# A change to a kernel

A Trainium2 kernel in Tile. Each change is traced through the code before it is run; then its result is given, and at the end why.

## The kernel

This version passes the check below.

~~~python
import math
from contextlib import ExitStack
import concourse.bass as bass
import concourse.tile as tile
from concourse import mybir
from concourse.masks import make_identity
from concourse._compat import with_exitstack
F32 = mybir.dt.float32
I32 = mybir.dt.int32
AF = mybir.ActivationFunctionType
ALU = mybir.AluOpType
AX = mybir.AxisListType
PSUM = bass.MemoryType.PSUM
P = 128
D = 256
NH = 16
HD = 16
BLK = 16
FF = 704
HF = FF // 2
HC = [(0, 128), (128, 128), (256, 96)]
HP = 384
LN_EPS = 1e-5
EXP_BITS = 0x7F800000
MAGIC = 1.5 * 2.0**22
BELOW = 1.0 - 2.0**-21
def blocks(ap, n=BLK):
    return ap.rearrange("p (g e) -> p g e", e=n)
def over_blocks(ap, n=BLK):
    return ap.unsqueeze(2).to_broadcast([ap.shape[0], ap.shape[1], n])
@with_exitstack
def kernel_body(
    ctx: ExitStack,
    tc: tile.TileContext,
    x: bass.AP,
    a_wqT: bass.AP,
    a_wkT: bass.AP,
    a_wvT: bass.AP,
    a_wq: bass.AP,
    a_wk: bass.AP,
    a_bq: bass.AP,
    a_bk: bass.AP,
    a_bv: bass.AP,
    a_mapT: bass.AP,
    b_wqT: bass.AP,
    b_wkT: bass.AP,
    b_wvT: bass.AP,
    b_wwT: bass.AP,
    b_wrT: bass.AP,
    b_woT: bass.AP,
    b_bq: bass.AP,
    b_bk: bass.AP,
    b_bv: bass.AP,
    b_bw: bass.AP,
    b_br: bass.AP,
    b_bo: bass.AP,
    w_gate: bass.AP,
    w_up: bass.AP,
    w_down: bass.AP,
    out: bass.AP,
):
    nc = tc.nc
    S, NB, _ = x.shape
    NJ = NB // P
    GT = S * P
    KC = D // P
    NV = D + 2 * NH
    wp = ctx.enter_context(tc.tile_pool(name="w", bufs=1))
    xp = ctx.enter_context(tc.tile_pool(name="x", bufs=8))
    small = ctx.enter_context(tc.tile_pool(name="small", bufs=4))
    fp = ctx.enter_context(tc.tile_pool(name="f", bufs=2))
    ps = ctx.enter_context(tc.tile_pool(name="ps", bufs=2, space=PSUM))
    def one(shape, name, pool=wp, dtype=F32):
        return pool.tile(shape, dtype, tag=name, name=name)
    def ps_mm(name):
        return ps.tile([P, 512], F32, tag="mm", name=name, bufs=4)
    def ps_tp(name):
        return ps.tile([P, 512], F32, tag="tp", name=name, bufs=2)
    def ps_side(name):
        return ps.tile([P, 512], F32, tag="side", name=name, bufs=2)
    def group_tile(name):
        return fp.tile([P, S, D], F32, tag="tok", name=name, bufs=4)
    def turned_tile(name):
        return fp.tile([P, KC, GT], F32, tag="turned", name=name, bufs=6)
    ident = one([P, P], "ident")
    make_identity(nc, ident)
    nhalf = one([P, S], "nhalf")
    nc.gpsimd.memset(nhalf, -0.5)
    xj = {}
    def load_x(j, name):
        xj[j] = xp.tile([P, S, D], F32, tag="x", name=f"{name}{j}")
        nc.sync.dma_start(
            xj[j], x[:, j * P : (j + 1) * P, :].rearrange("s p d -> p s d")
        )
    def load_wT(dst, src):
        nc.scalar.dma_start(dst, src.rearrange("(c p) n -> p c n", p=P))
    def load_row(dst, src):
        nc.scalar.dma_start(dst, src.unsqueeze(0).to_broadcast([P, src.shape[0]]))
    wgT = one([P, KC, FF], "wgT")
    wuT = one([P, KC, FF], "wuT")
    wdT = one([P, 6, D], "wdT")
    wvz = one([P, KC, 2 * D], "wvz")
    bvz = one([P, 2 * D], "bvz")
    wqkB = one([P, KC, 2 * D], "wqkB")
    wvgB = one([P, KC, NV], "wvgB")
    woB = one([P, KC, D], "woB")
    bqkB = one([P, 2 * D], "bqkB")
    bvgB = one([P, NV], "bvgB")
    boB = one([P, D], "boB")
    lb = one([P, 1], "lb")
    hqs = [one([P, 2, HP], f"hq{i}", fp) for i in range(3)]
    for hq in hqs:
        nc.gpsimd.memset(hq[:, :, HF:], 0.0)
    norms = {}
    def new_norm(key, pool=small, bufs=6):
        kw = dict(bufs=bufs) if pool is small else {}
        tag = "" if pool is small else f"{key[0]}{key[1]}"
        mv = pool.tile([P, S, 2], F32, tag="mv" + tag, name=f"mv_{key[0]}{key[1]}", **kw)
        rstd = pool.tile([P, S], F32, tag="rstd" + tag, name=f"rstd_{key[0]}{key[1]}", **kw)
        norms[key] = mv, rstd
    def take_stats(key, xs, s):
        bn = small.tile([P, 6], F32, tag="bn", name=f"bn_{key[0]}{key[1]}_{s}")
        nc.vector.bn_stats(bn, xs)
        nc.vector.bn_aggr(norms[key][0][:, s, :], bn)
    def take_rstd(key):
        mv, y = norms[key]
        v = small.tile([P, S], F32, tag="vare", name=f"vare_{key[0]}{key[1]}")
        t = small.tile([P, S], F32, tag="newt", name=f"newt_{key[0]}{key[1]}")
        nc.gpsimd.tensor_scalar(v, mv[:, :, 1], 1.0, LN_EPS, ALU.mult, ALU.add)
        nc.gpsimd.tensor_tensor(y, v, nhalf, ALU.pow)
        nc.gpsimd.tensor_mul(t, y, y)
        nc.gpsimd.tensor_mul(t, t, v)
        nc.gpsimd.tensor_scalar(t, t, -0.5, 1.5, ALU.mult, ALU.add)
        nc.gpsimd.tensor_mul(y, y, t)
    def normalize(dst, key, j):
        mv, rstd = norms[key]
        for s in range(S):
            nc.vector.tensor_scalar(
                dst[:, s, :],
                xj[j][:, s, :],
                mv[:, s, 0:1],
                rstd[:, s : s + 1],
                ALU.subtract,
                ALU.mult,
            )
    def transpose_group(dst, src, name):
        for c in range(KC):
            tp = ps_tp(f"{name}_{c}")
            for s in range(S):
                nc.tensor.transpose(
                    tp[:, s * P : (s + 1) * P], src[:, s, c * P : (c + 1) * P], ident
                )
            nc.scalar.copy(dst[:, c, :], tp)
    def quantize(pool, src, dst, p, n, name, wide=1024):
        g = n // BLK
        amax = pool.tile([P, wide // BLK], F32, tag="amax", name=f"amax_{name}")[:p, :g]
        sc = pool.tile([P, wide // BLK], F32, tag="sc", name=f"sc_{name}")[:p, :g]
        rs = pool.tile([P, wide // BLK], F32, tag="rs", name=f"rs_{name}")[:p, :g]
        a = pool.tile([P, wide], F32, tag="qa", name=f"qa_{name}")[:p, :n]
        m = pool.tile([P, wide], F32, tag="qm", name=f"qm_{name}")[:p, :n]
        nc.vector.tensor_reduce(
            amax, blocks(src), AX.X, ALU.max, apply_absolute_value=True
        )
        nc.vector.tensor_scalar(sc, amax, 1.0 / 6.0, 1e-12, ALU.mult, ALU.max)
        nc.vector.reciprocal(rs, sc)
        nc.vector.scalar_tensor_tensor(
            blocks(a), blocks(src), BELOW, over_blocks(rs), ALU.mult, ALU.mult
        )
        nc.vector.tensor_scalar(
            m.bitcast(I32), a.bitcast(I32), EXP_BITS, None, ALU.bitwise_and
        )
        nc.vector.tensor_scalar(m, m, 1.0, MAGIC, ALU.max, ALU.mult)
        nc.vector.tensor_add(a, a, m)
        nc.vector.tensor_sub(a, a, m)
        scb = over_blocks(sc)
        a = blocks(a)
        if len(dst.shape) == 4:
            a = a.rearrange("p (h g) e -> p h g e", h=dst.shape[1])
            scb = scb.rearrange("p (h g) e -> p h g e", h=dst.shape[1])
        nc.gpsimd.tensor_mul(dst, a, scb)
    def prepare_ffn(pool):
        R = FF // 8
        for w, wT, name in ((w_gate, wgT, "g"), (w_up, wuT, "u")):
            for i in range(4):
                raw = pool.tile([P, FF], F32, tag="wraw", name=f"w{name}{i}")[:R, : 2 * D]
                nc.gpsimd.dma_start(
                    raw.rearrange("p (t k) -> p t k", t=2),
                    w[2 * R * i : 2 * R * (i + 1), :].rearrange("(t p) k -> p t k", p=R),
                )
                wq = pool.tile([P, FF], F32, tag="wq", name=f"wq{name}{i}")[:R, : 2 * D]
                quantize(fp, raw, blocks(wq), R, 2 * D, f"w{name}{i}")
                tp = ps_tp(f"tpw{name}{i}")
                for c in range(KC):
                    for t in range(2):
                        nc.tensor.transpose(
                            tp[:, (2 * c + t) * R : (2 * c + t + 1) * R],
                            wq[:, t * D + c * P : t * D + (c + 1) * P],
                            ident[:R, :R],
                        )
                nc.scalar.copy(
                    wT[:, :, 2 * R * i : 2 * R * (i + 1)],
                    tp[:, : 4 * R].rearrange("p (c n) -> p c n", c=2),
                )
        for i in range(2):
            raw = pool.tile([P, FF], F32, tag="wraw", name=f"wd{i}")
            nc.gpsimd.dma_start(raw, w_down[i * P : (i + 1) * P, :])
            wq = pool.tile([P, FF], F32, tag="wq", name=f"wqd{i}")
            quantize(fp, raw, blocks(wq), P, FF, f"wd{i}")
            for h in range(2):
                tp = ps_tp(f"tpwd{i}{h}")
                for c, (at, n) in enumerate(HC):
                    nc.tensor.transpose(
                        tp[:n, c * P : (c + 1) * P],
                        wq[:, h * HF + at : h * HF + at + n],
                        ident,
                    )
                nc.scalar.copy(
                    wdT[:, 3 * h : 3 * h + 2, i * P : (i + 1) * P],
                    tp[:, : 2 * P].rearrange("p (c n) -> p c n", c=2),
                )
                n = HC[2][1]
                nc.scalar.copy(
                    wdT[:n, 3 * h + 2, i * P : (i + 1) * P], tp[:n, 2 * P : 3 * P]
                )
    def attention_a_sums():
        with tc.tile_pool(name="a1", bufs=1) as ap1:
            wqkA = one([P, KC, 2 * D], "wqkA", ap1)
            for j in range(NJ):
                load_x(j, "xa")
                if j == 0:
                    load_wT(wqkA[:, :, :D], a_wqT)
                    load_wT(wqkA[:, :, D:], a_wkT)
            bcol = one([P, 4], "bcol", ap1)
            nc.scalar.dma_start(bcol[:, 0:2], a_bq.rearrange("(c p) -> p c", p=P))
            nc.scalar.dma_start(bcol[:, 2:4], a_bk.rearrange("(c p) -> p c", p=P))
            wnat = one([P, 2, KC, D], "wnat", ap1)
            load_wT(wnat[:, 0], a_wq)
            load_wT(wnat[:, 1], a_wk)
            mapT = one([P, KC, P], "mapT", ap1)
            nc.gpsimd.memset(mapT, 0.0)
            for h in range(NH):
                o = (h % 8) * HD
                nc.gpsimd.dma_start(mapT[o : o + HD, h // 8, o : o + HD], a_mapT[h])
            load_wT(wvz[:, :, :D], a_wvT)
            load_row(bvz[:, :D], a_bv)
            load_wT(wqkB[:, :, :D], b_wqT)
            load_wT(wqkB[:, :, D:], b_wkT)
            load_wT(wvgB[:, :, :D], b_wvT)
            load_wT(wvgB[:, :, D : D + NH], b_wwT)
            load_wT(wvgB[:, :, D + NH :], b_wrT)
            load_wT(woB, b_woT)
            load_row(bqkB[:, :D], b_bq)
            load_row(bqkB[:, D:], b_bk)
            load_row(bvgB[:, :D], b_bv)
            load_row(bvgB[:, D : D + NH], b_bw)
            load_row(bvgB[:, D + NH :], b_br)
            load_row(boB, b_bo)
            ones = one([P, P], "ones", ap1)
            nc.gpsimd.memset(ones, 1.0)
            grow = one([P, 2 * D], "grow", ap1)
            load_row(grow[:, :D], a_bq)
            load_row(grow[:, D:], a_bk)
            xna = [one([P, S, D + 1], f"xna{i}", ap1) for i in range(2)]
            for t in xna:
                nc.gpsimd.memset(t[:, :, D:], 1.0)
            gram = [ps_side(f"gram{c}") for c in range(KC)]
            for j in range(NJ):
                new_norm(("a", j), wp)
                for s in range(S):
                    take_stats(("a", j), xj[j][:, s, :], s)
                take_rstd(("a", j))
                xn = xna[j % 2]
                normalize(xn[:, :, :D], ("a", j), j)
                for s in range(S):
                    edge = dict(start=(j + s == 0), stop=(j == NJ - 1 and s == S - 1))
                    for c in range(KC):
                        nc.tensor.matmul(
                            gram[c][:, : D + 1 - c * P],
                            xn[:, s, c * P : (c + 1) * P],
                            xn[:, s, c * P :],
                            **edge,
                        )
            prepare_ffn(ap1)
            g00 = one([P, P], "g00", ap1)
            nc.vector.tensor_copy(g00, gram[0][:, :P])
            g01 = one([P, P], "g01", ap1)
            nc.vector.tensor_scalar_mul(g01, gram[0][:, P:D], 2.0)
            g11 = one([P, P], "g11", ap1)
            nc.vector.tensor_copy(g11, gram[1][:, :P])
            sums = one([P, KC], "sums", ap1)
            nc.vector.tensor_scalar_mul(sums[:, 0:1], gram[0][:, D : D + 1], 2.0)
            nc.vector.tensor_scalar_mul(sums[:, 1:2], gram[1][:, P : P + 1], 2.0)
            prod = one([P, KC, 2 * D], "prod", ap1)
            for c in range(KC):
                mm = ps_mm(f"gw{c}")
                if c == 0:
                    nc.tensor.matmul(mm, g00, wqkA[:, 0, :], start=True, stop=True)
                else:
                    nc.tensor.matmul(mm, g01, wqkA[:, 0, :], start=True, stop=False)
                    nc.tensor.matmul(mm, g11, wqkA[:, 1, :], start=False, stop=True)
                nc.vector.scalar_tensor_tensor(
                    prod[:, c, :], grow, sums[:, c : c + 1], mm, ALU.mult, ALU.add
                )
            nc.vector.tensor_mul(prod, prod, wqkA)
            part = one([P, 2], "part", ap1)
            nc.vector.tensor_reduce(
                part, prod.rearrange("p c (t m) -> p t c m", t=2), AX.XY, ALU.add
            )
            tot = ps_mm("tot")
            nc.tensor.matmul(tot[:, 0:2], ones, part, start=True, stop=True)
            nc.vector.tensor_mul(grow, grow, grow)
            ssq = one([P, 2], "ssq", ap1)
            nc.vector.tensor_reduce(
                ssq, grow.rearrange("p (t m) -> p t m", t=2), AX.X, ALU.add
            )
            nc.vector.scalar_tensor_tensor(
                ssq, ssq, float(NJ * S * P), tot[:, 0:2], ALU.mult, ALU.add
            )
            rn = one([P, 2], "rn", ap1)
            nc.scalar.activation(rn, ssq, AF.Sqrt)
            nc.vector.reciprocal(rn, rn)
            nc.vector.tensor_mul(ssq, ssq, rn)
            nc.vector.tensor_mul(ssq, ssq, rn)
            nc.vector.tensor_reduce(lb, ssq, AX.X, ALU.add)
            nc.vector.tensor_scalar(
                lb, lb, -0.5, -math.log(HD), ALU.mult, ALU.add
            )
            bmat = one([P, 4, P], "bmat", ap1)
            nc.vector.tensor_copy(bmat, bcol.unsqueeze(2).to_broadcast([P, 4, P]))
            def fold(dst, lhs):
                for t in range(2):
                    mm = ps_mm(f"fold{t}")
                    for c in range(KC):
                        nc.tensor.matmul(
                            mm[:, c * P : (c + 1) * P],
                            lhs(t, c),
                            mapT[:, c, :],
                            start=True,
                            stop=True,
                        )
                    if t == 0:
                        nc.vector.tensor_scalar_mul(dst, mm[:, :D], rn[:, 0:1])
                    else:
                        nc.vector.scalar_tensor_tensor(
                            dst, mm[:, :D], rn[:, 1:2], dst, ALU.mult, ALU.add
                        )
            for e in range(KC):
                fold(wvz[:, e, D:], lambda t, c: wnat[:, t, c, e * P : (e + 1) * P])
            fold(bvz[:, D:], lambda t, c: bmat[:, 2 * t + c, :])
    def attention_a(j):
        xnT = turned_tile(f"xnT{j}")
        def begin():
            load_x(j, "x")
            xn = group_tile(f"xnA{j}")
            normalize(xn, ("a", j), j)
            transpose_group(xnT, xn, f"tpA{j}")
            new_norm(("f1", j))
        def half(h):
            vz = fp.tile([P, 2, 2 * D], F32, tag="vz", name=f"vz{j}_{h}")
            for i in range(2):
                s = 2 * h + i
                mm = ps_side(f"vzp{j}_{s}")
                for c in range(KC):
                    nc.tensor.matmul(
                        mm,
                        xnT[:, c, s * P : (s + 1) * P],
                        wvz[:, c, :],
                        start=(c == 0),
                        stop=(c == KC - 1),
                    )
                nc.vector.tensor_add(vz[:, i, :], mm, bvz)
            e = fp.tile([P, 2, D], F32, tag="e", name=f"e{j}_{h}")
            nc.scalar.activation(e, vz[:, :, D:], AF.Exp, bias=lb)
            st = small.tile([P, 2 * NH], F32, tag="st", name=f"st{j}_{h}")
            nc.vector.tensor_reduce(
                st, e.rearrange("p i (n m) -> p (i n) m", m=HD), AX.X, ALU.add
            )
            rst = small.tile([P, 2 * NH], F32, tag="rst", name=f"rst{j}_{h}")
            nc.vector.reciprocal(rst, st)
            def by_head(ap):
                return ap.rearrange("p i (n m) -> p i n m", m=HD)
            def heads(ap):
                return over_blocks(ap).rearrange("p (i n) m -> p i n m", i=2)
            nc.gpsimd.tensor_mul(by_head(e), by_head(vz[:, :, :D]), heads(st))
            nc.gpsimd.tensor_mul(by_head(e), by_head(e), heads(rst))
            xs = xj[j][:, 2 * h : 2 * h + 2, :]
            nc.vector.tensor_add(xs, xs, e)
            for i in range(2):
                take_stats(("f1", j), xj[j][:, 2 * h + i, :], 2 * h + i)
        return [begin, lambda: half(0), lambda: half(1)]
    xqT = {}
    def ffn_in(k, j):
        key = (f"f{k}", j)
        def begin():
            take_rstd(key)
            xn = group_tile(f"xn{k}_{j}")
            normalize(xn, key, j)
            xq = group_tile(f"xq{k}_{j}")
            quantize(
                fp,
                xn.rearrange("p s d -> p (s d)"),
                blocks(xq.rearrange("p s d -> p (s d)")),
                P,
                S * D,
                f"x{k}_{j}",
            )
            xqT[key] = turned_tile(f"xqT{k}_{j}")
            transpose_group(xqT[key], xq, f"tpF{k}_{j}")
            if k == 1:
                new_norm(("b", j))
        return [begin]
    n_hidden = [0]
    def ffn(k, j, s):
        key = (f"f{k}", j)
        tag = f"{k}_{j}_{s}"
        hq = hqs[n_hidden[0] % 3]
        n_hidden[0] += 1
        h = fp.tile([P, FF], F32, tag="h", name=f"h{tag}")
        for half in range(2):
            cols = slice(half * HF, (half + 1) * HF)
            g = ps_mm(f"g{tag}_{half}")
            u = ps_mm(f"u{tag}_{half}")
            for c in range(KC):
                lhs = xqT[key][:, c, s * P : (s + 1) * P]
                edge = dict(start=(c == 0), stop=(c == KC - 1))
                nc.tensor.matmul(g[:, :HF], lhs, wgT[:, c, cols], **edge)
                nc.tensor.matmul(u[:, :HF], lhs, wuT[:, c, cols], **edge)
            sil = fp.tile([P, HF], F32, tag="sil", name=f"sil{tag}_{half}")
            nc.scalar.activation(sil, g[:, :HF], AF.Silu)
            nc.vector.tensor_mul(h[:, cols], sil, u[:, :HF])
        quantize(
            fp,
            h,
            hq[:, :, :HF].rearrange("p h (g e) -> p h g e", e=BLK),
            P,
            FF,
            f"h{tag}",
        )
        def project_out():
            hqT = fp.tile([P, 6, P], F32, tag="hqT", name=f"hqT{tag}")
            for half in range(2):
                tp = ps_tp(f"tph{tag}_{half}")
                for c in range(3):
                    nc.tensor.transpose(
                        tp[:, c * P : (c + 1) * P],
                        hq[:, half, c * P : (c + 1) * P],
                        ident,
                    )
                nc.scalar.copy(
                    hqT[:, 3 * half : 3 * half + 3, :],
                    tp[:, :HP].rearrange("p (c n) -> p c n", c=3),
                )
            o = ps_side(f"o{tag}")
            for i in range(6):
                n = HC[i % 3][1]
                nc.tensor.matmul(
                    o[:, :D], hqT[:n, i, :], wdT[:n, i, :], start=(i == 0), stop=(i == 5)
                )
            xs = xj[j][:, s, :]
            nc.vector.tensor_add(xs, xs, o[:, :D])
            if k == 2:
                nc.sync.dma_start(out[s, j * P : (j + 1) * P, :], xs)
            else:
                take_stats(("b", j), xs, s)
        return project_out
    def attention_b(j):
        key = ("b", j)
        xT = {}
        def begin():
            take_rstd(key)
            xn = group_tile(f"xnB{j}")
            normalize(xn, key, j)
            nc.gpsimd.tensor_add(
                xj[j], xj[j], boB.unsqueeze(1).to_broadcast([P, S, D])
            )
            xT[0] = turned_tile(f"xTB{j}")
            transpose_group(xT[0], xn, f"tpB{j}")
            xT["qk"] = bp.tile([P, S, 2 * D], F32, tag="qk", name=f"qk{j}", bufs=1)
            xT["vg"] = bp.tile([P, S, NV], F32, tag="vg", name=f"vg{j}")
            new_norm(("f2", j))
        def project_in(s):
            a, b = ps_side(f"qkp{j}_{s}"), ps_side(f"vgp{j}_{s}")
            for m, w in ((a, wqkB), (b[:, :NV], wvgB)):
                for c in range(KC):
                    nc.tensor.matmul(
                        m,
                        xT[0][:, c, s * P : (s + 1) * P],
                        w[:, c, :],
                        start=(c == 0),
                        stop=(c == KC - 1),
                    )
            nc.vector.tensor_add(xT["qk"][:, s, :], a, bqkB)
            nc.vector.tensor_add(xT["vg"][:, s, :], b[:, :NV], bvgB)
        def norms_and_gates():
            q2 = xT["qk"].rearrange("p s f -> p (s f)")
            n2 = S * 2 * NH
            ss = bp.tile([P, n2], F32, tag="ss", name=f"ss{j}")
            for i in range(2):
                half = slice(i * S * D, (i + 1) * S * D)
                sq = bp.tile([P, S * D], F32, tag="pp", name=f"sqB{j}_{i}", bufs=3)
                nc.scalar.activation(sq, q2[:, half], AF.Square)
                nc.vector.tensor_reduce(
                    ss[:, i * n2 // 2 : (i + 1) * n2 // 2], blocks(sq), AX.X, ALU.add
                )
            nc.vector.tensor_scalar_max(ss, ss, 1e-24)
            rn = bp.tile([P, n2], F32, tag="rnB", name=f"rnB{j}")
            nc.scalar.activation(rn, ss, AF.Sqrt)
            nc.vector.reciprocal(rn, rn)
            nc.gpsimd.tensor_mul(blocks(q2), blocks(q2), over_blocks(rn))
            xT["gate"] = bp.tile([P, S, 2 * NH], F32, tag="gate", name=f"gate{j}")
            nc.scalar.activation(xT["gate"], xT["vg"][:, :, D:], AF.Sigmoid)
            xT["sc"] = bp.tile([P, S, S * NH], F32, tag="scB", name=f"scB{j}")
            xT["ob"] = group_tile(f"ob{j}")
        def scores(s):
            qk, sc, gate = xT["qk"], xT["sc"], xT["gate"]
            pr = bp.tile([P, S, D], F32, tag="pp", name=f"pr{j}_{s}", bufs=3)
            nc.vector.tensor_mul(
                pr, qk[:, s : s + 1, :D].to_broadcast([P, S, D]), qk[:, :, D:]
            )
            nc.vector.tensor_reduce(
                sc[:, s, :], pr.rearrange("p s (n e) -> p (s n) e", e=HD), AX.X, ALU.add
            )
            scs = sc[:, s, :].rearrange("p (t n) -> p t n", n=NH)
            nc.gpsimd.tensor_mul(scs, scs, gate[:, :, :NH])
            nc.gpsimd.tensor_mul(
                scs, scs, gate[:, s : s + 1, NH:].to_broadcast([P, S, NH])
            )
        def mix(s):
            pv = bp.tile([P, S, D], F32, tag="pp", name=f"pv{j}_{s}", bufs=3)
            nc.gpsimd.tensor_mul(
                pv.rearrange("p t (n e) -> p t n e", e=HD),
                xT["vg"][:, :, :D].rearrange("p t (n e) -> p t n e", e=HD),
                over_blocks(xT["sc"][:, s, :]).rearrange("p (t n) e -> p t n e", n=NH),
            )
            nc.vector.tensor_reduce(
                xT["ob"][:, s, :], pv.rearrange("p t f -> p f t"), AX.X, ALU.add
            )
        def project_out():
            oT = turned_tile(f"oT{j}")
            transpose_group(oT, xT["ob"], f"tpO{j}")
            for s in range(S):
                o = ps_side(f"oB{j}_{s}")
                for c in range(KC):
                    nc.tensor.matmul(
                        o[:, :D],
                        oT[:, c, s * P : (s + 1) * P],
                        woB[:, c, :],
                        start=(c == 0),
                        stop=(c == KC - 1),
                    )
                xs = xj[j][:, s, :]
                nc.vector.tensor_add(xs, xs, o[:, :D])
                take_stats(("f2", j), xs, s)
        return [
            begin,
            *(lambda s=s: project_in(s) for s in range(S)),
            norms_and_gates,
            *(lambda s=s: scores(s) for s in range(S)),
            *(lambda s=s: mix(s) for s in range(S)),
            project_out,
        ]
    pending = []
    attention_a_sums()
    bp = ctx.enter_context(tc.tile_pool(name="b", bufs=2))
    for j in range(-2, NJ + 3):
        sides = []
        for stage, i in (
            (attention_a, j + 2),
            (lambda i: ffn_in(1, i), j + 1),
            (lambda i: ffn_in(2, i), j - 2),
            (attention_b, j - 1),
        ):
            if 0 <= i < NJ:
                sides.append(stage(i))
        tiles = [
            (k, i, s)
            for s in range(S)
            for k, i in ((1, j), (2, j - 3))
            if 0 <= i < NJ
        ]
        pieces = [
            (n / len(side), piece) for side in sides for n, piece in enumerate(side)
        ]
        pieces.sort(key=lambda p: p[0])
        for t, tile_of in enumerate(tiles):
            rest = ffn(*tile_of)
            if pending:
                pending.pop()()
            pending.append(rest)
            while pieces and pieces[0][0] * len(tiles) <= t:
                pieces.pop(0)[1]()
        for _, piece in pieces:
            piece()
    pending.pop()()
_A, _B, _F = "L0_attn_a_", "L0_attn_b_", "L0_ffn_"
_INS = [
    (_A + "x", (0, 1, 2)),
    (_A + "Wq", (1, 0)),
    (_A + "Wk", (1, 0)),
    (_A + "Wv", (1, 0)),
    (_A + "Wq", (0, 1)),
    (_A + "Wk", (0, 1)),
    (_A + "bq", (0,)),
    (_A + "bk", (0,)),
    (_A + "bv", (0,)),
    (_A + "weights", (0, 2, 1)),
    (_B + "Wq_w", (1, 0)),
    (_B + "Wk_w", (1, 0)),
    (_B + "Wv_w", (1, 0)),
    (_B + "Ww_w", (1, 0)),
    (_B + "Wr_w", (1, 0)),
    (_B + "Wo_w", (1, 0)),
    (_B + "Wq_b", (0,)),
    (_B + "Wk_b", (0,)),
    (_B + "Wv_b", (0,)),
    (_B + "Ww_b", (0,)),
    (_B + "Wr_b", (0,)),
    (_B + "Wo_b", (0,)),
    (_F + "w_gate", (0, 1)),
    (_F + "w_up", (0, 1)),
    (_F + "w_down", (0, 1)),
]
def kernel(**inputs):
    import numpy as _np
    import concourse.bacc as _bacc
    import concourse.tile as _tile
    from concourse import mybir as _mybir
    from concourse.bass_utils import run_bass_kernel_spmd as _run
    nc = _bacc.Bacc("TRN2", target_bir_lowering=False, num_devices=1)
    arrays, args = {}, []
    for i, (name, axes) in enumerate(_INS):
        a = _np.ascontiguousarray(_np.transpose(_np.asarray(inputs[name]), axes))
        key = f"in_{i}_{name}_dram"
        arrays[key] = a
        args.append(
            nc.dram_tensor(key, a.shape, _mybir.dt.from_np(a.dtype), kind="ExternalInput").ap()
        )
    shape = _np.shape(inputs["L0_attn_a_x"])
    args.append(nc.dram_tensor("out_0_dram", shape, F32, kind="ExternalOutput").ap())
    with _tile.TileContext(nc) as tc:
        kernel_body(tc, *args)
    r = _run(nc, [arrays], core_ids=[0])
    return r.results[0]["out_0_dram"]
~~~

## The check

Each version is built for the chip and then run in the instruction-level simulator with its race detector on. The run must end, and the outputs must be finite and agree with the reference within bounds. A version can fail by a data race, a semaphore race, a deadlock, NaN or inf, wrong values, a read of memory that it has not written, or a refusal by the build. The simulator fills memory that was never written with NaN and refuses most reads of bytes that still belong to an earlier tile. Tile gives a tile its slot at its first write; tiles of one tag take their slots in the order in which the code first writes them, while other ready work may be reordered; a deadlock over slots is found when the kernel is built.

## Change 1, to the kernel above

~~~diff
--- before.py
+++ after.py
@@ -6,7 +6,7 @@
 from concourse.masks import make_identity
 from concourse._compat import with_exitstack
 F32 = mybir.dt.float32
-I32 = mybir.dt.int32
+BF16 = mybir.dt.bfloat16
 AF = mybir.ActivationFunctionType
 ALU = mybir.AluOpType
 AX = mybir.AxisListType
@@ -18,11 +18,11 @@
 BLK = 16
 FF = 704
 HF = FF // 2
-HC = [(0, 128), (128, 128), (256, 96)]
-HP = 384
+FB = FF // BLK
+HC = [(i * 128, min(128, FF - i * 128)) for i in range(6)]
 LN_EPS = 1e-5
-EXP_BITS = 0x7F800000
-MAGIC = 1.5 * 2.0**22
+UP = 2.0**22
+FLOOR = 2.0**22 + 2.0
 BELOW = 1.0 - 2.0**-21
 def blocks(ap, n=BLK):
     return ap.rearrange("p (g e) -> p g e", e=n)
@@ -76,14 +76,18 @@
         return ps.tile([P, 512], F32, tag="mm", name=name, bufs=4)
     def ps_tp(name):
         return ps.tile([P, 512], F32, tag="tp", name=name, bufs=2)
+    def ps_grid(name, n):
+        return ps.tile([P, n], BF16, tag="tp", name=name, bufs=2)
     def ps_side(name):
         return ps.tile([P, 512], F32, tag="side", name=name, bufs=2)
     def group_tile(name):
-        return fp.tile([P, S, D], F32, tag="tok", name=name, bufs=4)
+        return fp.tile([P, S, D], F32, tag="tok", name=name, bufs=3)
     def turned_tile(name):
         return fp.tile([P, KC, GT], F32, tag="turned", name=name, bufs=6)
     ident = one([P, P], "ident")
     make_identity(nc, ident)
+    ident16 = one([P, P], "ident16", dtype=BF16)
+    nc.vector.tensor_copy(ident16, ident)
     nhalf = one([P, S], "nhalf")
     nc.gpsimd.memset(nhalf, -0.5)
     xj = {}
@@ -108,9 +112,6 @@
     bvgB = one([P, NV], "bvgB")
     boB = one([P, D], "boB")
     lb = one([P, 1], "lb")
-    hqs = [one([P, 2, HP], f"hq{i}", fp) for i in range(3)]
-    for hq in hqs:
-        nc.gpsimd.memset(hq[:, :, HF:], 0.0)
     norms = {}
     def new_norm(key, pool=small, bufs=6):
         kw = dict(bufs=bufs) if pool is small else {}
@@ -151,33 +152,35 @@
                     tp[:, s * P : (s + 1) * P], src[:, s, c * P : (c + 1) * P], ident
                 )
             nc.scalar.copy(dst[:, c, :], tp)
-    def quantize(pool, src, dst, p, n, name, wide=1024):
+    def to_blocks(src, p, n, name, wide):
         g = n // BLK
-        amax = pool.tile([P, wide // BLK], F32, tag="amax", name=f"amax_{name}")[:p, :g]
-        sc = pool.tile([P, wide // BLK], F32, tag="sc", name=f"sc_{name}")[:p, :g]
-        rs = pool.tile([P, wide // BLK], F32, tag="rs", name=f"rs_{name}")[:p, :g]
-        a = pool.tile([P, wide], F32, tag="qa", name=f"qa_{name}")[:p, :n]
-        m = pool.tile([P, wide], F32, tag="qm", name=f"qm_{name}")[:p, :n]
+        tag = f"{wide}"
+        amax = fp.tile([P, wide // BLK], F32, tag="amax" + tag, name=f"amax_{name}")[:p, :g]
+        sc = fp.tile([P, wide // BLK], F32, tag="sc" + tag, name=f"sc_{name}")[:p, :g]
+        rs = fp.tile([P, wide // BLK], F32, tag="rs" + tag, name=f"rs_{name}")[:p, :g]
+        a = fp.tile([P, wide], F32, tag="qa" + tag, name=f"qa_{name}")[:p, :n]
+        m = fp.tile([P, wide], BF16, tag="qm" + tag, name=f"qm_{name}")[:p, :n]
         nc.vector.tensor_reduce(
             amax, blocks(src), AX.X, ALU.max, apply_absolute_value=True
         )
         nc.vector.tensor_scalar(sc, amax, 1.0 / 6.0, 1e-12, ALU.mult, ALU.max)
         nc.vector.reciprocal(rs, sc)
         nc.vector.scalar_tensor_tensor(
-            blocks(a), blocks(src), BELOW, over_blocks(rs), ALU.mult, ALU.mult
+            blocks(a), blocks(src), -BELOW, over_blocks(rs), ALU.mult, ALU.mult
         )
-        nc.vector.tensor_scalar(
-            m.bitcast(I32), a.bitcast(I32), EXP_BITS, None, ALU.bitwise_and
+        nc.scalar.activation(m, a, AF.Abs, scale=UP)
+        return sc, a, m
+    def to_grid(dst, a, m):
+        nc.vector.scalar_tensor_tensor(a, m, FLOOR, a, ALU.max, ALU.add)
+        nc.vector.scalar_tensor_tensor(dst, m, FLOOR, a, ALU.max, ALU.subtract)
+    def quantize(src, dst, p, n, name):
+        sc, a, m = to_blocks(src, p, n, name, 1024)
+        to_grid(a, a, m)
+        nc.gpsimd.tensor_mul(blocks(dst), blocks(a), over_blocks(sc))
+    def spread(dst, src):
+        nc.sync.dma_start(
+            dst, src.unsqueeze(1).to_broadcast([src.shape[0], BLK, src.shape[1]])
         )
-        nc.vector.tensor_scalar(m, m, 1.0, MAGIC, ALU.max, ALU.mult)
-        nc.vector.tensor_add(a, a, m)
-        nc.vector.tensor_sub(a, a, m)
-        scb = over_blocks(sc)
-        a = blocks(a)
-        if len(dst.shape) == 4:
-            a = a.rearrange("p (h g) e -> p h g e", h=dst.shape[1])
-            scb = scb.rearrange("p (h g) e -> p h g e", h=dst.shape[1])
-        nc.gpsimd.tensor_mul(dst, a, scb)
     def prepare_ffn(pool):
         R = FF // 8
         for w, wT, name in ((w_gate, wgT, "g"), (w_up, wuT, "u")):
@@ -188,7 +191,7 @@
                     w[2 * R * i : 2 * R * (i + 1), :].rearrange("(t p) k -> p t k", p=R),
                 )
                 wq = pool.tile([P, FF], F32, tag="wq", name=f"wq{name}{i}")[:R, : 2 * D]
-                quantize(fp, raw, blocks(wq), R, 2 * D, f"w{name}{i}")
+                quantize(raw, wq, R, 2 * D, f"w{name}{i}")
                 tp = ps_tp(f"tpw{name}{i}")
                 for c in range(KC):
                     for t in range(2):
@@ -205,23 +208,21 @@
             raw = pool.tile([P, FF], F32, tag="wraw", name=f"wd{i}")
             nc.gpsimd.dma_start(raw, w_down[i * P : (i + 1) * P, :])
             wq = pool.tile([P, FF], F32, tag="wq", name=f"wqd{i}")
-            quantize(fp, raw, blocks(wq), P, FF, f"wd{i}")
+            quantize(raw, wq, P, FF, f"wd{i}")
             for h in range(2):
                 tp = ps_tp(f"tpwd{i}{h}")
-                for c, (at, n) in enumerate(HC):
+                for c in range(3):
+                    at, n = HC[3 * h + c]
                     nc.tensor.transpose(
-                        tp[:n, c * P : (c + 1) * P],
-                        wq[:, h * HF + at : h * HF + at + n],
-                        ident,
+                        tp[:n, c * P : (c + 1) * P], wq[:, at : at + n], ident
                     )
+                full = 3 - h
                 nc.scalar.copy(
-                    wdT[:, 3 * h : 3 * h + 2, i * P : (i + 1) * P],
-                    tp[:, : 2 * P].rearrange("p (c n) -> p c n", c=2),
-                )
-                n = HC[2][1]
-                nc.scalar.copy(
-                    wdT[:n, 3 * h + 2, i * P : (i + 1) * P], tp[:n, 2 * P : 3 * P]
-                )
+                    wdT[:, 3 * h : 3 * h + full, i * P : (i + 1) * P],
+                    tp[:, : full * P].rearrange("p (c n) -> p c n", c=full),
+                )
+            n = HC[5][1]
+            nc.scalar.copy(wdT[:n, 5, i * P : (i + 1) * P], tp[:n, 2 * P : 3 * P])
     def attention_a_sums():
         with tc.tile_pool(name="a1", bufs=1) as ap1:
             wqkA = one([P, KC, 2 * D], "wqkA", ap1)
@@ -391,68 +392,90 @@
     xqT = {}
     def ffn_in(k, j):
         key = (f"f{k}", j)
+        got = {}
         def begin():
             take_rstd(key)
             xn = group_tile(f"xn{k}_{j}")
             normalize(xn, key, j)
-            xq = group_tile(f"xq{k}_{j}")
-            quantize(
-                fp,
-                xn.rearrange("p s d -> p (s d)"),
-                blocks(xq.rearrange("p s d -> p (s d)")),
-                P,
-                S * D,
-                f"x{k}_{j}",
-            )
-            xqT[key] = turned_tile(f"xqT{k}_{j}")
-            transpose_group(xqT[key], xq, f"tpF{k}_{j}")
+            got["q"] = to_blocks(
+                xn.rearrange("p s d -> p (s d)"), P, S * D, f"x{k}_{j}", 1024
+            )
             if k == 1:
                 new_norm(("b", j))
-        return [begin]
-    n_hidden = [0]
+        def scales():
+            sc = got["q"][0].rearrange("p (s g) -> p s g", s=S)
+            g = D // BLK
+            tp = ps_side(f"tpsx{k}_{j}")
+            for s in range(S):
+                nc.tensor.transpose(tp[:g, s * P : (s + 1) * P], sc[:, s, :], ident)
+            scT = fp.tile([g, GT], F32, tag="scTx", name=f"scTx{k}_{j}")
+            nc.scalar.copy(scT, tp[:g])
+            got["sc"] = turned_tile(f"scx{k}_{j}")
+            for c in range(KC):
+                spread(got["sc"][:, c, :], scT[c * g // KC : (c + 1) * g // KC, :])
+        def end():
+            _, a, m = got["q"]
+            xq = fp.tile([P, S, D], BF16, tag="xq", name=f"xq{k}_{j}")
+            to_grid(xq.rearrange("p s d -> p (s d)"), a, m)
+            tp = ps_grid(f"tpF{k}_{j}", KC * GT)
+            for c in range(KC):
+                for s in range(S):
+                    nc.tensor.transpose(
+                        tp[:, c * GT + s * P : c * GT + (s + 1) * P],
+                        xq[:, s, c * P : (c + 1) * P],
+                        ident16,
+                    )
+            xqT[key] = got["sc"]
+            nc.vector.tensor_mul(
+                xqT[key], tp.rearrange("p (c n) -> p c n", c=KC), got["sc"]
+            )
+        return [begin, scales, end]
     def ffn(k, j, s):
         key = (f"f{k}", j)
         tag = f"{k}_{j}_{s}"
-        hq = hqs[n_hidden[0] % 3]
-        n_hidden[0] += 1
-        h = fp.tile([P, FF], F32, tag="h", name=f"h{tag}")
-        for half in range(2):
-            cols = slice(half * HF, (half + 1) * HF)
-            g = ps_mm(f"g{tag}_{half}")
-            u = ps_mm(f"u{tag}_{half}")
-            for c in range(KC):
-                lhs = xqT[key][:, c, s * P : (s + 1) * P]
-                edge = dict(start=(c == 0), stop=(c == KC - 1))
-                nc.tensor.matmul(g[:, :HF], lhs, wgT[:, c, cols], **edge)
-                nc.tensor.matmul(u[:, :HF], lhs, wuT[:, c, cols], **edge)
-            sil = fp.tile([P, HF], F32, tag="sil", name=f"sil{tag}_{half}")
-            nc.scalar.activation(sil, g[:, :HF], AF.Silu)
-            nc.vector.tensor_mul(h[:, cols], sil, u[:, :HF])
-        quantize(
-            fp,
-            h,
-            hq[:, :, :HF].rearrange("p h (g e) -> p h g e", e=BLK),
-            P,
-            FF,
-            f"h{tag}",
-        )
+        got = {}
+        def hidden():
+            h = fp.tile([P, FF], F32, tag="h", name=f"h{tag}")
+            for half in range(2):
+                cols = slice(half * HF, (half + 1) * HF)
+                g = ps_mm(f"g{tag}_{half}")
+                u = ps_mm(f"u{tag}_{half}")
+                for c in range(KC):
+                    lhs = xqT[key][:, c, s * P : (s + 1) * P]
+                    edge = dict(start=(c == 0), stop=(c == KC - 1))
+                    nc.tensor.matmul(g[:, :HF], lhs, wgT[:, c, cols], **edge)
+                    nc.tensor.matmul(u[:, :HF], lhs, wuT[:, c, cols], **edge)
+                sil = fp.tile([P, HF], F32, tag="sil", name=f"sil{tag}_{half}")
+                nc.scalar.activation(sil, g[:, :HF], AF.Silu)
+                nc.vector.tensor_mul(h[:, cols], sil, u[:, :HF])
+            got["q"] = to_blocks(h, P, FF, f"h{tag}", FF)
+        def grid():
+            sc, a, m = got["q"]
+            tp = ps_side(f"tps{tag}")
+            nc.tensor.transpose(tp[:FB, :P], sc, ident)
+            scT = fp.tile([FB, P], F32, tag="scTh", name=f"scTh{tag}")
+            nc.scalar.copy(scT, tp[:FB, :P])
+            got["sc"] = fp.tile([P, 6, P], F32, tag="hqT", name=f"hqT{tag}", bufs=3)
+            for i, (at, n) in enumerate(HC):
+                spread(got["sc"][:n, i, :], scT[at // BLK : (at + n) // BLK, :])
+            got["hq"] = fp.tile([P, FF], BF16, tag="hq", name=f"hq{tag}")
+            to_grid(got["hq"], a, m)
         def project_out():
-            hqT = fp.tile([P, 6, P], F32, tag="hqT", name=f"hqT{tag}")
-            for half in range(2):
-                tp = ps_tp(f"tph{tag}_{half}")
-                for c in range(3):
-                    nc.tensor.transpose(
-                        tp[:, c * P : (c + 1) * P],
-                        hq[:, half, c * P : (c + 1) * P],
-                        ident,
-                    )
-                nc.scalar.copy(
-                    hqT[:, 3 * half : 3 * half + 3, :],
-                    tp[:, :HP].rearrange("p (c n) -> p c n", c=3),
-                )
+            hqT = got["sc"]
+            tp = ps_grid(f"tph{tag}", 6 * P)
+            for i, (at, n) in enumerate(HC):
+                nc.tensor.transpose(
+                    tp[:n, i * P : (i + 1) * P], got["hq"][:, at : at + n], ident16
+                )
+            nc.vector.tensor_mul(
+                hqT[:, :5, :],
+                tp[:, : 5 * P].rearrange("p (c n) -> p c n", c=5),
+                hqT[:, :5, :],
+            )
+            n = HC[5][1]
+            nc.vector.tensor_mul(hqT[:n, 5, :], tp[:n, 5 * P :], hqT[:n, 5, :])
             o = ps_side(f"o{tag}")
-            for i in range(6):
-                n = HC[i % 3][1]
+            for i, (_, n) in enumerate(HC):
                 nc.tensor.matmul(
                     o[:, :D], hqT[:n, i, :], wdT[:n, i, :], start=(i == 0), stop=(i == 5)
                 )
@@ -462,7 +485,7 @@
                 nc.sync.dma_start(out[s, j * P : (j + 1) * P, :], xs)
             else:
                 take_stats(("b", j), xs, s)
-        return project_out
+        return [hidden, grid, project_out]
     def attention_b(j):
         key = ("b", j)
         xT = {}
@@ -564,14 +587,14 @@
     bp = ctx.enter_context(tc.tile_pool(name="b", bufs=2))
     for j in range(-2, NJ + 3):
         sides = []
-        for stage, i in (
-            (attention_a, j + 2),
-            (lambda i: ffn_in(1, i), j + 1),
-            (lambda i: ffn_in(2, i), j - 2),
-            (attention_b, j - 1),
+        for stage, i, at in (
+            (attention_a, j + 2, 0.0),
+            (lambda i: ffn_in(1, i), j + 1, 0.0),
+            (lambda i: ffn_in(2, i), j - 2, 0.0),
+            (attention_b, j - 1, 0.25),
         ):
             if 0 <= i < NJ:
-                sides.append(stage(i))
+                sides.append((at, stage(i)))
         tiles = [
             (k, i, s)
             for s in range(S)
@@ -579,19 +602,24 @@
             if 0 <= i < NJ
         ]
         pieces = [
-            (n / len(side), piece) for side in sides for n, piece in enumerate(side)
+            (at + (1.0 - at) * n / len(side), piece)
+            for at, side in sides
+            for n, piece in enumerate(side)
         ]
         pieces.sort(key=lambda p: p[0])
         for t, tile_of in enumerate(tiles):
-            rest = ffn(*tile_of)
-            if pending:
-                pending.pop()()
-            pending.append(rest)
+            pending.append(ffn(*tile_of))
+            for parts in reversed(pending):
+                parts.pop(0)()
+            pending[:] = [parts for parts in pending if parts]
             while pieces and pieces[0][0] * len(tiles) <= t:
                 pieces.pop(0)[1]()
         for _, piece in pieces:
             piece()
-    pending.pop()()
+    while pending:
+        for parts in reversed(pending):
+            parts.pop(0)()
+        pending[:] = [parts for parts in pending if parts]
 _A, _B, _F = "L0_attn_a_", "L0_attn_b_", "L0_ffn_"
 _INS = [
     (_A + "x", (0, 1, 2)),
~~~

### Trace

**Step 1. Hunks in order.**
- Constants: `I32`, `EXP_BITS`, `MAGIC`, `HP` go. `BF16`, `FB` = 44, `UP`, `FLOOR` come. `HC` becomes six chunks, five of 128 and (640, 64).
- Allocators: `ps_grid` (bf16, tag "tp"), tag "tok" 4 to 3 slots, new `ident16`.
- `hqs` and its memsets are removed.
- `quantize` is split into `to_blocks`, `to_grid`, `quantize`. New `spread` DMA on sync. Tags gain a width suffix.
- `prepare_ffn`: the new `wdT` chunking.
- `ffn_in`: three pieces. `scales` fills a "turned" tile by DMA and `end` multiplies into it.
- `ffn`: three parts, with tags hq, scTh, hqT (3 slots).
- Driver: attention_b starts at 0.25, and a three-deep `pending`.

**Step 2. Rounding arithmetic.** Does `to_grid` give the old grid? `a` now holds -v. `m` = bf16(2^22·|v|). With M = max(m, 2^22+2), the first op stores M - v and the second gives M - (M - v).
- |v| <= 1: M = 2^22+2, so M - v stays in [2^22, 2^23), step 0.5.
- |v| = 1.5: step 0.5. |v| = 3: M is in [2^23, 2^24), step 1. |v| = 5: M is in [2^24, 2^25), step 2.
- v = 2.003: bf16 gives M = 2^23, and M - v falls below 2^23, where the step is 0.5; the result is 2.0, as with step 1. v = 1.998 and v = -1.998 both give magnitude 2. At 4 the same holds.
- v = 1.001: m = 2^22, and the floor keeps M - v above 2^22. That is what the +2 is for.

Ties: M is an even multiple of each step, so parity matches the old magic number. The sign is restored by `-BELOW`. The values are the old ones, and multiples of 0.5 up to 6 are exact in bf16.

**Step 3. In-place and operand rules.** `to_grid(a, a, m)` reads and writes the same elements at the same index. Both inputs of `scalar_tensor_tensor` are SBUF tiles starting at partition 0. `tensor_mul(xqT[key], tp..., got["sc"])` has one PSUM input and writes fp32 to SBUF; the Trainium skill (PSUM) allows VectorE to read any dtype from PSUM but only one tensor input from it. GpSimd multiplies only SBUF tiles.

**Step 4. bf16 transposes.** `ps_grid(…, KC * GT)`: `tp` used 512 fp32 columns for S·128, and quantize's width 1024 equals S·D, so S = 4 and GT = 512. Then 1024 bf16 = 2048 bytes, one bank. The hidden one is 768·2 = 1536 bytes. Input, identity and output are all bf16. Each output run is 128 elements at an even offset, so the pairwise writing that the Trainium skill describes under PSUM lands each element at its own address. Nothing accumulates there, so cleared bits do not matter. Tags total 4+2+2 = 8 banks.

**Step 5. Scale spread.** `sc` is [128, 4, 16]. Each transpose writes `tp[:16, s*128:...]`, and the copy takes [16, 512], all written. `spread(got["sc"][:, c, :], scT[8c:8c+8, :])`: the source is 8 partitions, step 0 count 16, then 512 contiguous; the destination is 128 partitions by 512. Traversal order puts block b on partitions 16b..16b+15, which are features 128c+16b+e. The source step-0 dimension stays within its partition, and the partition moves in dim 0 only. A source may repeat. Are the unequal shapes [8,16,512] and [128,512] refused? Element counts agree (65,536), and the skill's DMA page derives k from both sides' slowest dims separately. No printed line shows a shape check; this remains unresolved.

**Step 6. Hidden spread and unwritten bytes.** i = 0: rows 0:8 to 128 partitions. i = 4: rows 32:40. i = 5: rows 40:44 to `[:64, 5, :]`. The multiply reads `hqT[:, :5]` and `hqT[:64, 5]`; `tp[:64, 640:768]` is written by the sixth transpose. The matmuls read `[:n]`. `wdT`: h=0 copies chunks 0..2, h=1 copies 3..4, and the tail copies `tp[:64, 256:384]` from the h=1 tile to chunk 5. No read goes past those rows, so losing the zero padding is harmless.

**Step 7. Pipeline order.** In `reversed(pending)`, step t runs hidden(t), grid(t-1), project_out(t-2). Does attention_b(j) begin before the last project_out of ffn(1, j)? Iteration 0 has four tiles; (1,0,3) gets hidden at t=3. Iteration 1: grid at t=0, project_out at t=1, and `0.25 * 4 <= 1` releases begin after it in the same t. In a middle iteration of eight tiles, (1,j,3) is t=6, so grid is t=7, project_out next t=0, and begin comes at t=2. At j = NJ there are four tiles: project_out at t=0, begin at t=1. This needs no empty iteration, so NJ >= 3; NB is not printed, though eight x buffers suggest it is larger. ffn_in(2) follows attention_b's project_out, run in the preceding iteration. The final `while pending` drains the rest.

**Step 8. Slots.**
- qa704, qm704, sc704: hidden(t) writes while t-1 waits for grid; two live, two slots.
- hq: grid(t-1) before project_out(t-2), two of two. hqT: two of three.
- qa1024 and companions: ffn_in(1) and ffn_in(2) both hold from begin to end; two of two. Weight quantizing is over by then. scTx and xq: at most two.
- tok: xn tiles last one piece each and `ob` is one more; at most two of three.
- turned at t=3: xqT of both k, xnT, xTB, and two scx tiles: six of six. oT comes at 0.95, after xnT (ends by 2/3) and xTB (0.45).
- x: loads J+2 while J-3 and, until t=1, J-4 live: seven of eight.
- side: `gram` holds both slots, but `prepare_ffn` takes only tp. project_in takes two, released in order.

Every first write counted in these bullets is satisfiable in code order, so a slot cycle has no starting point among them.

**Step 9. Space.** Old fp: tok 16384, turned 24576, hq0-2 at pool bufs 2 = 18432, small 1536, qa+qm 16384, vz 8192, e 4096, h 5632, sil 2816, hqT 6144: 104192. New fp: 12288+24576+1536+8192+4096+1152+5632+2816+8192+4096+5632+2816+9216+4096+1024+4096+2816 = 102272. `ident16` adds 256. Net 1664 bytes less than the passing version; the other pools are unchanged.

**Step 10. Ordering of DMA and compute.** The spread DMAs write tracked tiles, and the multiplies read those tiles, so the dependencies are recorded and Tile sets the waits. scT reuse waits on the DMA reads likewise. No hand-made semaphore exists.

**Step 11. Weighing.** No fault was followed to an end. The riskiest new access is the broadcast `spread` into `hqT`/`scx`, closed for values by `scT[at // BLK : (at + n) // BLK, :]` matching 16 rows per block. What remains is a builder refusal of the shapes or a scheduling surprise at six of six turned slots. The forecast is a pass.

Verdict before the run: it passes the check (chance of passing: 77 in 100).

### Result

The version passed the check. It also gave the right result on a Trainium2 chip.

## Why change 1 passed

A near version read memory that it had not written, or went out of bounds:

~~~text
RuntimeError: Attempt to read data for sbuf tensor mv_b0_1130 (id: 282) accessed memory that's partially uninitialized
~~~

From that version to this one:

~~~diff
--- before.py
+++ after.py
@@ -588,12 +588,12 @@
     for j in range(-2, NJ + 3):
         sides = []
-        for stage, i in (
-            (attention_a, j + 2),
-            (lambda i: ffn_in(1, i), j + 1),
-            (lambda i: ffn_in(2, i), j - 2),
-            (attention_b, j - 1),
+        for stage, i, at in (
+            (attention_a, j + 2, 0.0),
+            (lambda i: ffn_in(1, i), j + 1, 0.0),
+            (lambda i: ffn_in(2, i), j - 2, 0.0),
+            (attention_b, j - 1, 0.25),
         ):
             if 0 <= i < NJ:
-                sides.append(stage(i))
+                sides.append((at, stage(i)))
         tiles = [
             (k, i, s)
@@ -603,5 +603,7 @@
         ]
         pieces = [
-            (n / len(side), piece) for side in sides for n, piece in enumerate(side)
+            (at + (1.0 - at) * n / len(side), piece)
+            for at, side in sides
+            for n, piece in enumerate(side)
         ]
         pieces.sort(key=lambda p: p[0])
~~~

The delicate place is `attention_b(j)`'s `begin`. Its `take_rstd(key)` reads `mv[:, :, 1]` for all four s, and slice s is written only by `take_stats(("b", j), xs, s)` inside the matching `project_out`. That function is now the third part of `ffn`, two tile steps after `hidden`.

Tile (1,0,3) runs `hidden` at t=3 of iteration 0. In iteration 1, which has four tiles, it runs `grid` at t=0 and `project_out` at t=1. With `(attention_b, j - 1, 0.25)`, `begin` is released when `0.25 * 4 <= t`, so at t=1. It comes after that step's parts, because the `while pieces` loop follows the `pending` loop. With eight tiles, `begin` waits for t=2 and the last `project_out` is done by t=1.

The near version has `n / len(side)`, which is 0 for `begin`. It is therefore traced at t=0 of iteration 1, when only slices 0 to 2 of that tile have been written. The message names `mv_b0` and "partially uninitialized", which fits the unwritten slice 3. It does not name the reading instruction; `take_rstd` is the likely one.

The rule is how Tile records dependencies: they follow traced order, so a read traced before its write has nothing to wait for.

The trace in hindsight. The forecast was right. Step 7 decided it: grid at t=0, `project_out` at t=1, and `begin` released by `0.25 * 4 <= 1` in the same t. The near version's failure is exactly that order lost. Recounted: the tile steps, 104192 and 102272 bytes, the 1664 saved, six turned tiles at t=3, and seven of eight x buffers. The result settles the doubt left in step 5: the build accepts the [8,16,512] source against a [128,512] destination. It also shows that six of six turned slots build without a deadlock, and that NJ is at least 3 at these inputs, so that iteration NJ, where the last `attention_b` begins, has tiles (iterations -2 and -1 never have any). Step 7's NJ >= 3 rested on an unprinted NB.

To carry over. When a software-pipelined stage is split into more parts, recount the step at which its last part writes each value, and compare it with the release step of every consumer piece, in the iterations with the fewest tiles as well as in the full ones.
